# A change to a kernel

A Trainium2 kernel in raw Bass. Each change is traced through the code before it is run; then its result is given, and at the end why.

## The inputs

From the reference program:

~~~python
kernel_name = 'mk_gnn_resnorm_d1_gnn_r64_0eac73'
_drawn_inputs = setup_inputs
def setup_inputs(seed: int=0):
    np.random.seed(seed)
    _w = jnp.asarray
    def _rec_inputs():
        import jax
        import jax.numpy as jnp
        _gk = jax.random.key(seed)
        x = -0.000202 + 1 * jax.random.normal(jax.random.fold_in(_gk, 1), (100000, 128), jnp.float32)
        src = jax.random.randint(jax.random.fold_in(_gk, 2), (50000,), 0, 100000, jnp.int32)
        dst = jnp.minimum((100000 * jax.random.uniform(jax.random.fold_in(_gk, 3), (50000,)) ** 2.0).astype(jnp.int32), 99999)
        _o = jnp.argsort(dst, stable=True)
        src = src[_o]
        dst = dst[_o]
        return (x, src, dst)
    x, src, dst = _rec_inputs()
    def _L0_gnn_setup():
        import jax, jax.numpy as jnp
        import numpy as np
        N_NODES = 50000
        N_EDGES = 12500
        IN_CH = 128
        OUT_CH = 128
        key = jax.random.key(seed)
        k1, k2, k3, k4 = jax.random.split(key, 4)
        x = jax.random.normal(k1, (N_NODES, IN_CH), dtype=jnp.float32)
        edge_index = jax.random.randint(k2, (2, N_EDGES), 0, N_NODES, dtype=jnp.int64)
        W = jax.random.normal(k3, (OUT_CH, IN_CH), dtype=jnp.float32) / np.sqrt(IN_CH)
        b = jax.random.normal(k4, (OUT_CH,), dtype=jnp.float32) * 0.01
        agg_weight = jnp.ones((1,), dtype=jnp.float32)
        return {'x': x, 'edge_index': edge_index, 'W': W, 'b': b, 'agg_weight': agg_weight}
    _L0_gnn_all = _L0_gnn_setup()
    _L0_gnn_in = {k: v for k, v in _L0_gnn_all.items() if k in ('W', 'b', 'agg_weight')}
    del _L0_gnn_all
    return {'x': x, 'src': src, 'dst': dst, 'L0_gnn_W': _L0_gnn_in['W'], 'L0_gnn_b': _L0_gnn_in['b'], 'L0_gnn_agg_weight': _L0_gnn_in['agg_weight']}
def setup_inputs(seed=0):
    import zlib
    import numpy as np
    out = dict(_drawn_inputs(seed))
    spreads = {}
    factors = {'L0_gnn_b': 8.0}
    for name, (base, spread) in spreads.items():
        noise = np.random.default_rng([zlib.crc32(name.encode()), seed]).standard_normal(out[name].shape)
        drawn = base * np.exp(spread * noise) if base else spread * noise
        out[name] = jnp.asarray(drawn.astype(out[name].dtype))
    for name, factor in factors.items():
        out[name] = (out[name] * factor).astype(out[name].dtype)
    return out
~~~

## The kernel

This version passes the check below. Parts that the changes do not touch are left out, as marked.

~~~python
import concourse.bass as bass
from concourse import mybir
from contextlib import ExitStack
def gnn_resnorm_kernel(nc, x, src, dst, W, b, agg_weight, hi_scratch, place_scratch, out, most=128):
    f32, i32 = mybir.dt.float32, mybir.dt.int32
    bf16, f16, f32r = mybir.dt.bfloat16, mybir.dt.float16, mybir.dt.float32r
    ALU, ACT, AX = mybir.AluOpType, mybir.ActivationFunctionType, mybir.AxisListType.X
    P = 128
    N, D = x.shape
    E = src.shape[0]
    GN = 4 * P
    G = N // GN
    PL = (N - G * GN) // 4
    GA = G + 1
    SPAN_G, LISTS = 8, 17
    SPAN_N = SPAN_G * GN
    SPAN_BITS = 12
    PERIODS = -(-GA // SPAN_G)
    TAIL = 144
    FIRST = [-(-SPAN_N * k // LISTS) for k in range(LISTS + 1)]
    NB = LISTS * (PERIODS - 1) + sum(FIRST[k] < (GA - (PERIODS - 1) * SPAN_G) * GN for k in range(LISTS))
    WIN = [(FIRST[k] - TAIL) % GN for k in range(LISTS)]
    WIDTH = [FIRST[k + 1] - FIRST[k] + TAIL for k in range(LISTS)]
    SW = max(WIDTH) + max(WIDTH) % 2
    TAIL_FROM = SPAN_N - LISTS * TAIL
    CLASS = [[k for k in range(LISTS) if max(FIRST[k] - TAIL, 0) // GN == u] for u in range(SPAN_G)]
    CLASS_OF = [next(u for u in range(SPAN_G) if k in CLASS[u]) for k in range(LISTS)]
    LAST_IN = [[k for k in range(LISTS) if (FIRST[k + 1] - 1) // GN == u] for u in range(SPAN_G)]
    PARTS = []
# ... lines 30 to 36 left out
    LO = 16
    LO_BITS = 4
    HI = 56
    NS = HI * LO // 2
    C = -(-E // P)
    BC = 16
    HC = BC // 2
    B = -(-C // BC)
    CA = B * BC
    KB = 4
    BY_PE = [10] * (B - 3) + [13, BC, C - (B - 1) * BC]
    SCATTERS = C - sum(BY_PE)
    PAD = 1 << 17
    FULL = 1 << 30
    RING = 8
    R = 8
    RO = 4
    RX = 2
    XR = 1
    EPS = 1e-5
    assert NS > NB and 1 << SPAN_BITS == SPAN_N and 1 << LO_BITS == LO and CA <= KB * P and GN == 512 and NB <= 512 and N <= 1 << 17
    ctx = ExitStack()
    with ctx:
        def sb(name, shape, dt=f32):
            return ctx.enter_context(nc.sbuf_tensor(name, shape, dt))
        def sem(name):
            return ctx.enter_context(nc.semaphore(name))
        def at_least(eng, s, count):
            if not isinstance(count, int) or count > 0:
                eng.wait_ge(s, count)
        ones = sb("ones", [P, P])
        ident = sb("ident", [P, P])
        earlier = sb("earlier", [P, P])
# ... lines 70 to 75 left out
        part = sb("part", [P, 1])
# ... lines 77 to 137 left out
        tab1, tab2 = turned[:, 0:NB], turned[:, NB:2 * NB]
        emp, low4 = (turned[:, i * NB:(i + 1) * NB].bitcast(i32) for i in (2, 3))
        tabi = sb("tabi", [P, NB], i32)
        tabq = sb("tabq", [P, NB], i32)
        table = sb("table", [P, NB, 2], i32)
        xg = sb("xg", [P, RX, LISTS, D])
        with ExitStack() as sorting:
            def sort_sb(name, shape, dt):
                return sorting.enter_context(nc.sbuf_tensor(name, shape, dt))
# ... lines 147 to 160 left out
        def halves(tile, ring):
            return tile[:].rearrange("p r k d -> p (r k d)").bitcast(bf16).rearrange(
                "p (r k d two) -> p r k d two", r=ring, k=LISTS, two=2)
# ... lines 164 to 168 left out
        rstd = sb("rstd", [P, R, 4])
        shift = sb("shift", [P, R, 4])
# ... lines 171 to 183 left out
        bank = [ctx.enter_context(nc.psum_tensor(f"bank{i}", [P, 512], f32)) for i in range(8)]
        TABLES = bank[0:2]
        PREFIX = bank[2:4]
        SORT = bank[4:6]
        SAME = bank[6:8]
        AGG, OUT, DEG = bank[0:2], bank[2:4] + bank[6:8], bank[4:6]
# ... lines 190 to 196 left out
        s_bp = sem("s_bp")
# ... lines 198 to 215 left out
        s_dec1 = sem("s_dec1")
        s_dec2 = sem("s_dec2")
# ... lines 218 to 236 left out
        s_place = sem("s_place")
        s_clean = sem("s_clean")
        s_idx = sem("s_idx")
        s_first = [sem(f"s_first{i}") for i in range(RX)]
        s_rest = [[sem(f"s_rest{i}_{u}") for u in range(SPAN_G)] for i in range(RX)]
        s_x = [sem(f"s_x{i}") for i in range(R)]
        s_st = [sem(f"s_st{i}") for i in range(R)]
        s_sel = sem("s_sel")
        s_upper = sem("s_upper")
# ... lines 246 to 248 left out
        s_aggc = sem("s_aggc")
        s_degc = sem("s_degc")
        s_zeroed = sem("s_zeroed")
        s_out = sem("s_out")
        s_h = sem("s_h")
        s_stats = sem("s_stats")
        s_std = sem("s_std")
        s_rstd = sem("s_rstd")
        s_y = sem("s_y")
        z_seed = sem("z_seed")
        z_init = sem("z_init")
        z_xg = sem("z_xg")
        z_hg = sem("z_hg")
        z_pT = sem("z_pT")
        z_xgT = sem("z_xgT")
        z_msg_ps = sem("z_msg_ps")
        z_eq = sem("z_eq")
        z_msg = sem("z_msg")
        z_comb = sem("z_comb")
# ... lines 268 to 277 left out
        def lagging(first, second):
            for k in range(B):
                first(k, k % 2, lambda lo, hi, k=k: second(k - 1, 1 - k % 2, lo, hi) if k else None)
            second(B - 1, (B - 1) % 2, 0, BY_PE[B - 1])
        def part_of(k, quarter):
            if k == 0:
                return 0, 0
            cuts = (0, BY_PE[k - 1] // 4, BY_PE[k - 1] // 2, BY_PE[k - 1])
            return cuts[quarter], cuts[quarter + 1]
        def hi_of(k, i):
            return oh_hi[:, k, i // 2, :, i % 2]
        def lo_of(k, i):
            return oh_lo[:, k, i // 2, :, i % 2]
        def before_tile(k, i):
            return sum(BY_PE[:k]) + i
        def rounds(stages):
            for i in range(GA + max(lag for _, lag in stages)):
                for stage, lag in stages:
                    g = i - lag
                    if 0 <= g < GA:
                        stage(g, g % R, g // R, g // SPAN_G, g // SPAN_G % RX, g // SPAN_G // RX)
        assert R % SPAN_G == 0 and max(WIDTH) <= GN
        block = ctx.enter_context(nc.Block())
        @block.sync
        def _(sp):
# ... lines 303 to 319 left out
            def load_rows(k):
                at_least(sp, s_hiT, k - 1)
                for half in range(2):
                    first = (2 * k + half) * (HC * P)
                    sp.dma_start(hi_row[half * 64:half * 64 + 64, k % 2], hi_scratch[first:first + HC * P].rearrange(
                        "(o n) -> o n", o=1).broadcast_to([64, HC * P])).then_inc(s_hrow[k % 2], 16)
# ... lines 326 to 340 left out
            with sp.If(flag):
# ... lines 342 to 345 left out
                def pass_group(g, rows, p):
                    sp.wait_ge(z_store, g * 16 + 16)
                    sp.dma_start(h[0:p, 0], rows).then_inc(z_h, 16)
                    sp.wait_ge(z_norm, g + 1)
                    sp.dma_start(rows, h[0:p, 0]).then_inc(z_store, 16)
                with sp.Fori(0, G) as g:
                    pass_group(g, out[bass.ds(g * GN, GN), :].rearrange("(p j) d -> p j d", j=4), P)
                pass_group(G, out[G * GN:N, :].rearrange("(p j) d -> p j d", j=4), PL)
                sp.wait_ge(z_store, G * 16 + 32)
            with sp.Else():
                sp.wait_ge(s_place, C - SCATTERS)
                def load(g, u, n, period, m, mn):
                    at_least(sp, s_h, g - R + 1)
                    if g == G:
                        sp.dma_start(xt[0:PL, u], x[G * GN:N, :].rearrange("(p j) d -> p j d", j=4)).then_inc(s_x[u], 16)
                    else:
                        sp.dma_start(xt[:, u], x[bass.ds(g * GN, GN), :].rearrange("(p j) d -> p j d", j=4)
                                     ).then_inc(s_x[u], 16)
                def store(g, u, n, period, m, mn):
                    sp.wait_ge(s_y, 4 * g + 4)
                    if g == G:
                        sp.dma_start(out[G * GN:N, :].rearrange("(p j) d -> p j d", j=4), y[0:PL, u]).then_inc(s_st[u], 16)
                    else:
                        sp.dma_start(out[bass.ds(g * GN, GN), :].rearrange("(p j) d -> p j d", j=4), y[:, u]
                                     ).then_inc(s_st[u], 16)
                rounds([(load, 0), (store, 7)])
                for u in range(R):
                    sp.wait_ge(s_st[u], 16 * len(range(u, GA, R)))
        @block.gpsimd
        def _(pool):
# ... lines 376 to 381 left out
            nc.gpsimd.iota(part[:], [[0, 1]], base=0, channel_multiplier=1,
                           allow_small_or_imprecise_dtypes=True).then_inc(s_const, 1)
            pool.wait_ge(s_made, 1)
            nc.gpsimd.affine_select(out=ident[:], in_=ones[:], compare_op=ALU.is_equal, fill=0.0, base=0,
                                    pattern=[[-1, P]], channel_multiplier=1).then_inc(s_const, 1)
# ... lines 387 to 395 left out
            nc.gpsimd.memset(guard[:], float(P)).then_inc(s_made, 1)
            pool.wait_ge(s_made, 2)
            nc.gpsimd.affine_select(out=guard[:], in_=guard[:], compare_op=ALU.is_equal, fill=0.0, base=-2 * NB,
                                    pattern=[[1, LO]], channel_multiplier=LO).then_inc(s_const, 1)
# ... lines 400 to 404 left out
            nc.gpsimd.memset(before_now[:], 0.0).then_inc(s_const, 1)
            pool.wait_ge(s_const, 14)
            pool.wait_ge(s_cvt, 6)
            nc.gpsimd.tensor_copy(src_idx[:], src_col[:]).then_inc(z_init, 1)
            nc.gpsimd.tensor_copy(dst_idx[:], dst_col[:]).then_inc(z_init, 1)
            pool.wait_ge(s_blanked, 16)
            for k in range(B - 1):
                pool.wait_ge(s_row, k + 1)
                pool.nop(nofuse=True)
                for i in range(BY_PE[k], BC):
                    nc.gpsimd.indirect_dma_start(
                        out=place_scratch, out_offset=bass.IndirectOffsetOnAxis(ap=place_row[:, k, i:i + 1], axis=0),
                        in_=word_col[:, k * BC + i], in_offset=None).then_inc(s_scatter, 16)
            pool.wait_ge(s_over, 1)
            flag = pool.value_load(over[0:1, 0:1], min_val=0, max_val=1)
            last_node = pool.to_reg(N - 1)
            with pool.If(flag):
                pool.wait_ge(s_place, C - SCATTERS)
                nc.gpsimd.memset(xg1[:], 0.0).then_inc(z_init, 1)
                nc.gpsimd.memset(hg[:], 0.0).then_inc(z_init, 1)
                pool.wait_ge(z_seed, 16)
                pool.wait_ge(z_init, 4)
                with pool.Fori(0, C) as c:
                    pool.wait_ge(z_now, 2 * c + 2)
                    pool.nop(nofuse=True)
                    nc.gpsimd.indirect_dma_start(
                        out=xg1[:], out_offset=None, in_=x, in_offset=bass.IndirectOffsetOnAxis(ap=now_dst[:], axis=0),
                        bounds_check=last_node, oob_is_err=False).then_inc(z_xg, 16)
                    nc.gpsimd.indirect_dma_start(
                        out=hg[:], out_offset=None, in_=out, in_offset=bass.IndirectOffsetOnAxis(ap=now_src[:], axis=0),
                        bounds_check=last_node, oob_is_err=False).then_inc(z_hg, 16)
                    pool.wait_ge(z_hnew, c + 1)
                    pool.nop(nofuse=True)
                    nc.gpsimd.indirect_dma_start(
                        out=out, out_offset=bass.IndirectOffsetOnAxis(ap=widx[:], axis=0), in_=msg[:], in_offset=None,
                        bounds_check=last_node, oob_is_err=False).then_inc(z_scat, 16)
                    pool.wait_ge(z_scat, c * 16 + 16)
                    pool.nop(nofuse=True)
            with pool.Else():
                pool.wait_ge(s_clean, 1)
                def gather(g, u, n, period, m, mn):
                    if g == 0:
                        pool.wait_ge(s_idx, 1)
                        pool.nop(nofuse=True)
                    elif g == RX * SPAN_G:
                        pool.wait_ge(s_idx, 2)
                    mine = LAST_IN[u % SPAN_G]
                    if g == GA - 1:
                        mine = [k for k in range(mine[0], LISTS) if period * LISTS + k < NB]
                    for turn, k in enumerate(mine):
                        if period >= RX:
                            if turn == 0 or k not in LAST_IN[u % SPAN_G]:
                                pool.wait_ge(s_sum, (period - RX) * SPAN_G + (FIRST[k + 1] - 1) // GN + 1)
                            elif turn == 1:
                                at_least(pool, s_out, g - RX * SPAN_G - 1)
                            pool.nop(nofuse=True)
                        nc.gpsimd.indirect_dma_start(
                            out=xg[:, m, k], out_offset=None, in_=x,
                            in_offset=bass.IndirectOffsetOnAxis(ap=table[:, period * LISTS + k, 0:1], axis=0)
                            ).then_inc(s_rest[m][CLASS_OF[k]] if k else s_first[m], 16)
                rounds([(gather, 0)])
        @block.tensor
        def _(pe):
# ... lines 468 to 470 left out
            def turn_rows(to, rows):
                for k in range(KB):
                    last = nc.tensor.transpose(to[:, k * P:(k + 1) * P], rows[:, k, :], ident[:])
                last.then_inc(s_cols, 1)
# ... lines 475 to 495 left out
            def count(k, q, place_some):
                hot = lambda i: oh_hiT[:, q, i % HC * P:(i % HC + 1) * P]
                before = lambda i: before_now[:, q, i // HC, i % HC * LO:(i % HC + 1) * LO]
                def counted(half):
                    return PREFIX[q][half * 64:half * 64 + HI, 0:(HC + 1) * LO]
                def prefix():
                    at_least(pe, s_bnow, 2 * (k - 1))
                    for i in range(HC):
                        left = HC - i
                        for half in range(2):
                            nc.tensor.matmul(counted(half)[:, (i + 1) * LO:].rearrange("h (c l) -> h c l", l=LO),
                                             hi_of(k, half * HC + i),
                                             lo_of(k, half * HC + i).unsqueeze(1).broadcast_to([P, left, LO]),
                                             start=(i == 0), stop=False, skip_group_check=True)
# ... lines 510 to 523 left out
                def same(c):
# ... lines 525 to 528 left out
                    for j in range(4):
                        for both in (c, c + 1):
# ... lines 531 to 534 left out
                            if j == 3:
                                last.then_inc(s_same, 1)
                def add(c):
                    pe.wait_ge(s_samec, k * 4 + (c + 1))
                    for j, i in enumerate(tiles_of(c)):
                        ranks = SORT[q][:, i * LO:(i + 1) * LO]
                        nc.tensor.matmul(ranks, hot(i), before(i), start=True, stop=False, skip_group_check=True)
                        last = nc.tensor.matmul(ranks, same_hi[:, c, j], lo_of(k, i), start=False, stop=True,
                                                skip_group_check=True)
                    return last
# ... lines 545 to 564 left out
                add(2)
                add(3).then_inc(s_q, 1)
                place_some(*part_of(k, 2))
            def place(k, q, lo, hi):
                for i in range(lo, hi):
                    no = before_tile(k, i)
                    pe.wait_ge(s_oh, 2 * no + 2)
                    pe.wait_ge(s_oh2, no + 1)
                    for w, hot in ((0, oh_s1[:, no % RING]), (1, oh_s2[:, no % RING])):
                        last = nc.tensor.matmul(TABLES[w][:, 0:NB], hot, oh_t[:, no % RING], start=(no == 0),
                                                stop=False, skip_group_check=True)
                    last.then_inc(s_place, 1)
            lagging(count, place)
            pe.wait_ge(s_samec, 4 * B)
            for _ in range(64):
                nc.tensor.matmul(SAME[0][:], ident_bf[:], not_earlier[:].rearrange("p c e -> p (c e)"),
                                 start=True, stop=True, skip_group_check=True)
            pe.wait_ge(s_over, 1)
            flag = pe.value_load(over[0:1, 0:1], min_val=0, max_val=1)
            with pe.If(flag):
                pe.wait_ge(s_dec1, 1)
                pe.wait_ge(s_dec2, 1)
                with pe.Fori(0, C) as c:
                    pe.wait_ge(z_xg, 16 * c + 16)
                    nc.tensor.transpose(pT, xg1[:], ident[:]).then_inc(z_pT, 1)
                    pe.wait_ge(z_xgT, 2 * c + 2)
                    nc.tensor.matmul(pR, ones[:], diag[:], start=True, stop=True)
                    nc.tensor.matmul(pM, xgT[:], wT[:], start=True, stop=True).then_inc(z_msg_ps, 1)
                    pe.wait_ge(z_msg, c + 1)
                    pe.wait_ge(z_eq, c + 1)
                    nc.tensor.matmul(pC, eq[:], msg[:], start=True, stop=True).then_inc(z_comb, 1)
            with pe.Else():
                pe.wait_ge(s_dec1, 1)
                pe.wait_ge(s_dec2, 1)
                def lists_of(g):
                    period = g // SPAN_G
                    return [((period + k // LISTS) % RX, (period + k // LISTS) % XR, k % LISTS, slice(lo, hi), slice(at, at + hi - lo))
                            for k, lo, hi, at in PARTS[g % SPAN_G] if period * LISTS + k < NB]
                def aggregate(g, u, n, period, m, mn):
                    last_group = g == GA - 1
                    q = u % 2
                    pe.wait_ge(s_lower, min(g + 2, GA) if u % SPAN_G == SPAN_G - 1 else g + 1)
                    if u % SPAN_G < SPAN_G - 1:
                        pe.wait_ge(s_sel, min(NB, LISTS * period + sum(len(c) for c in CLASS[:u % SPAN_G + 1])))
                    elif last_group:
                        pe.wait_ge(s_sel, LISTS * period + LISTS)
                    else:
                        pe.wait_ge(s_sel, LISTS * period + LISTS + 1)
                    lists = lists_of(g)
                    at_least(pe, s_aggc, g - 1)
# ... lines 615 to 622 left out
                    if q == 1:
# ... lines 624 to 631 left out
                        last.then_inc(s_agg, 2)
                def project(g, u, n, period, m, mn):
                    pe.wait_ge(s_aggc, g + 1)
                    nodes = [slice(j * P, (j + 1) * P) for j in range(4)]
# ... lines 636 to 649 left out
        def _(dve):
            step_no = [0]
            def after(ins):
                step_no[0] += 1
                ins.then_inc(s_bp, 1)
                dve.wait_ge(s_bp, step_no[0])
            V = nc.vector
            LSR, LSL, AND, OR, XOR = (ALU.logical_shift_right, ALU.logical_shift_left, ALU.bitwise_and,
# ... lines 658 to 669 left out
            after(V.tensor_scalar(e1[:], e1[:], float(TAIL_FROM), None, ALU.is_ge))
            V.scalar_tensor_tensor(turn[:, 2], e2[:], 2.0, e1[:], ALU.mult, ALU.add).then_inc(s_rows, 1)
            V.tensor_copy(hi_rows[:], e0[:]).then_inc(s_hi_rows, 1)
            dve.wait_ge(s_cols, 2)
# ... lines 674 to 685 left out
            def first_hots(k):
                dve.wait_ge(s_hrow[k], 32)
                V.tensor_scalar(oh_hiT[:, k], hi_row[:, k], part_half[:], None, ALU.is_equal).then_inc(s_hiT, 1)
# ... lines 689 to 693 left out
            heads, tails = (counts[:].rearrange("h (c two) -> h c two", two=2)[:, :, i] for i in range(2))
            V.scalar_tensor_tensor(excess[:], heads, -float(P), tails, ALU.add, ALU.add).then_inc(s_excess, 1)
            V.tensor_scalar(word1[:], e2[:], FULL, None, OR).then_inc(s_rows, 1)
            V.tensor_scalar(chunk[:], bucket[:], SPAN_BITS, None, LSR)
            V.tensor_scalar(e0[:], pos[:], GN - 1, 16, AND, LSL)
            after(V.tensor_scalar(e1[:], dst_rows[:], 15, 25, AND, LSL))
            V.tensor_copy(turn[:, 0], chunk[:])
            after(V.tensor_scalar(e0[:], e0[:], FULL, None, OR))
            V.tensor_tensor(word2[:], e0[:], e1[:], OR).then_inc(s_rows, 1)
            V.tensor_copy(turn[:, 3], src_rows[:]).then_inc(s_rows, 1)
            V.tensor_copy(turn[:, 4], dst_rows[:]).then_inc(s_rows, 1)
# ... lines 705 to 716 left out
            after(V.reciprocal(ratio_col[:, 0:early], w1_col[:, 0:early]))
            V.tensor_tensor(ratio_col[:, 0:early], w2_col[:, 0:early], ratio_col[:, 0:early], ALU.mult).then_inc(s_ratio, 1)
            dve.wait_ge(s_spilled, 16)
            origins = origin[0:HI].rearrange("h (c two) -> h c two", two=2)
            V.tensor_copy(origins[:, :, 0], spilled[:]).then_inc(s_origin, 1)
            V.tensor_tensor(origins[:, :, 1], spilled[:], heads, ALU.add).then_inc(s_origin, 1)
            after(V.tensor_tensor(head_end[:], spilled[:], heads, ALU.add))
            after(V.tensor_reduce(most_hi[:], head_end[:], AX, ALU.max))
            V.tensor_scalar(most_wide[:], ones[0:HI], most_hi[:], None, ALU.mult).then_inc(s_mx, 1)
            after(V.tensor_scalar(baw[:], b_bc[:], aw[:], None, ALU.mult))
            after(V.tensor_copy(b_parts[:, 0], baw[:]))
# ... lines 728 to 738 left out
            def rank(k, q, hots_some):
# ... lines 740 to 749 left out
                V.tensor_tensor(own[:].rearrange("p (c two) l -> p c two l", two=2),
                                SORT[q][:, 0:BC * LO].rearrange("p (c two l) -> p c two l", two=2, l=LO),
                                oh_lo[:, k].rearrange("p c l two -> p c two l"), ALU.mult).then_inc(s_own, 1)
                dve.wait_ge(s_own, k + 1)
                V.tensor_reduce(place_at[:], own[:], AX, ALU.add).then_inc(s_place_at, 1)
                dve.wait_ge(s_place_at, k + 1)
                V.tensor_scalar(beyond[:], place_at[:], float(P), float(P), ALU.is_ge, ALU.mult).then_inc(s_beyond, 1)
                dve.wait_ge(s_beyond, k + 1)
                V.scalar_tensor_tensor(slot[:, q], place_at[:], float(2 * P - 1), beyond[:], ALU.min, ALU.subtract
# ... lines 759 to 768 left out
                if k < B - 1:
# ... lines 770 to 772 left out
                    dve.wait_ge(s_linear, k + 1)
                    V.scalar_tensor_tensor(place_row[:, k], linear[:], keep[:], dump[:, k], ALU.mult, ALU.add).then_inc(s_row, 1)
            def spread(k, q, lo, hi):
                dve.wait_ge(s_slot, 2 * k + 2)
                for i in range(lo, hi):
                    no = before_tile(k, i)
                    at_least(dve, s_place, no - RING + 1)
                    V.tensor_scalar(oh_s1[:, no % RING], iota_nb[:, 0:P], slot[:, q, i:i + 1],
                                    w1_col[:, k * BC + i:k * BC + i + 1], ALU.is_equal, ALU.mult).then_inc(s_oh, 1)
                    V.tensor_scalar(oh_t[:, no % RING], iota_nb[:], t_now[:, q, i:i + 1], None, ALU.is_equal).then_inc(s_oh, 1)
            lagging(rank, spread)
            dve.wait_ge(s_over, 1)
            flag = dve.value_load(over[0:1, 0:1], min_val=0, max_val=1)
            dve.wait_ge(s_place, C - SCATTERS)
            dve.wait_ge(s_scattered, 16)
            i1, i2 = tab1.bitcast(i32), tab2.bitcast(i32)
            other1, other2 = (scattered[:, :, w].bitcast(i32) for w in range(2))
            V.tensor_tensor(i1, TABLES[0][:, 0:NB].bitcast(i32), other1, OR).then_inc(s_dec1, 1)
            dve.wait_ge(s_dec1, 1)
            dve.wait_ge(s_dec2, 1)
            def decode(lo, hi):
                c = slice(lo, hi)
                after(V.tensor_tensor(i2[:, c], i2[:, c], other2[:, c], OR))
                V.tensor_scalar(emp[:, c], i1[:, c], FULL, FULL, XOR, AND)
                V.tensor_scalar(low4[:, c], i2[:, c], 15 << 25, 25, AND, LSR)
                after(V.tensor_scalar(tabi[:, c], i1[:, c], 8191 << 16, 12, AND, LSR))
                after(V.tensor_tensor(low4[:, c], low4[:, c], tabi[:, c], OR))
                after(V.tensor_scalar(tabi[:, c], emp[:, c], 30, None, LSR))
                after(V.scalar_tensor_tensor(table[:, c, 0], tabi[:, c], part[:], low4[:, c], ALU.mult, ALU.add))
                after(V.tensor_scalar(emp[:, c], emp[:, c], 20, None, LSR))
                after(V.tensor_scalar(tabq[:, c], i2[:, c], (GN - 1) << 16, 16, AND, LSR))
                return V.tensor_tensor(table[:, c, 1], tabq[:, c], emp[:, c], OR)
            head = LISTS * RX
            decode(0, head).then_inc(s_idx, 1)
            with dve.If(flag):
                dve.wait_ge(z_init, 4)
                with dve.Fori(0, C) as c:
                    mine = src_col[:, bass.ds(c, 1)]
                    V.tensor_copy(now_dst[:], dst_idx[:, bass.ds(c, 1)]).then_inc(z_now, 1)
                    V.tensor_copy(now_src[:], src_idx[:, bass.ds(c, 1)]).then_inc(z_now, 1)
                    dve.wait_ge(z_pT, c + 1)
                    V.tensor_copy(xgT[:], pT).then_inc(z_xgT, 1)
                    V.tensor_scalar(diag[:], ident[:], mine, None, ALU.mult).then_inc(z_xgT, 1)
                    dve.wait_ge(z_msg_ps, c + 1)
                    V.tensor_tensor(msg[:], pM, baw[:], ALU.add).then_inc(z_msg, 1)
                    V.tensor_scalar(eq[:], pR, mine, None, ALU.is_equal).then_inc(z_eq, 1)
                    dve.wait_ge(z_eq, c + 1)
                    V.scalar_tensor_tensor(junk[:], eq[:], 1.0, earlier[:], ALU.mult, ALU.mult,
                                           accum_out=cnt[:]).then_inc(z_cnt, 1)
                    dve.wait_ge(z_cnt, 3 * c + 1)
                    V.tensor_scalar(skip[:], cnt[:], 1.0, float(1 << 20), ALU.min, ALU.mult).then_inc(z_cnt, 1)
                    dve.wait_ge(z_cnt, 3 * c + 2)
                    V.tensor_tensor(widx[:], skip[:], mine, ALU.add).then_inc(z_cnt, 1)
                    dve.wait_ge(z_comb, c + 1)
                    dve.wait_ge(z_hg, 16 * c + 16)
                    dve.wait_ge(z_cnt, 3 * c + 3)
                    V.tensor_tensor(msg[:], pC, hg[:], ALU.add).then_inc(z_hnew, 1)
                def layernorm(p, g):
                    dve.wait_ge(z_h, 16 * g + 16)
                    hh, qq = h[0:p, 0], xt[0:p, 0]
                    V.tensor_reduce(st[0:p, 0, :], hh, AX, ALU.add).then_inc(z_var, 1)
                    dve.wait_ge(z_var, 5 * g + 1)
                    V.tensor_scalar(st[0:p, 1, :], st[0:p, 0, :], 1.0 / D, None, ALU.mult).then_inc(z_var, 1)
                    dve.wait_ge(z_var, 5 * g + 2)
                    V.tensor_tensor(hh, hh, st[0:p, 1, :].unsqueeze(2).broadcast_to([p, 4, D]), ALU.subtract
                                    ).then_inc(z_var, 1)
                    dve.wait_ge(z_var, 5 * g + 3)
                    V.tensor_tensor(qq, hh, hh, ALU.mult).then_inc(z_sq, 1)
                    dve.wait_ge(z_sq, g + 1)
                    V.tensor_reduce(st[0:p, 2, :], qq, AX, ALU.add).then_inc(z_var, 1)
                    dve.wait_ge(z_var, 5 * g + 4)
                    V.tensor_scalar(st[0:p, 0, :], st[0:p, 2, :], 1.0 / D, EPS, ALU.mult, ALU.add).then_inc(z_var, 1)
                    dve.wait_ge(z_std, 2 * g + 1)
                    V.reciprocal(st[0:p, 2, :], st[0:p, 3, :]).then_inc(z_std, 1)
                    dve.wait_ge(z_std, 2 * g + 2)
                    V.tensor_tensor(hh, hh, st[0:p, 2, :].unsqueeze(2).broadcast_to([p, 4, D]), ALU.mult
                                    ).then_inc(z_norm, 1)
                with dve.Fori(0, G) as g:
                    layernorm(P, g)
                layernorm(PL, G)
            with dve.Else():
                decode(head, NB).then_inc(s_idx, 1)
                def select(g, u, n, period, m, mn):
                    if g == 0 or g == RX * SPAN_G:
                        dve.wait_ge(s_idx, 1 + period // RX)
                    at_least(dve, s_agg, g - (XR * SPAN_G - 2))
                    mine = [k for k in CLASS[u % SPAN_G] if period * LISTS + k < NB]
                    lists = slice(mine[0], mine[-1] + 1)
                    if u % SPAN_G == 0:
                        dve.wait_ge(s_first[m], 16 * mn + 16)
                    dve.wait_ge(s_rest[m][u % SPAN_G], 16 * mn * len([k for k in CLASS[u % SPAN_G] if k]) + 16 * len([k for k in mine if k]))
                    V.tensor_tensor(rest[:, m % XR, lists], xg[:, m, lists], top[:, m, lists, :, 1], ALU.subtract).then_inc(s_upper, 1)
                    for k in mine:
                        V.tensor_scalar(sel[:, m % XR, k, 0:WIDTH[k]], iota_win[:, WIN[k]:WIN[k] + WIDTH[k]],
                                        table[:, period * LISTS + k, 1:2], None, ALU.is_equal).then_inc(s_sel, 1)
                    dve.wait_ge(s_upper, g + 1)
                    V.tensor_tensor(xl[:, m % XR, lists], rest[:, m % XR, lists], middle[:, m % XR, lists, :, 1], ALU.subtract).then_inc(s_lower, 1)
                def add_x(g, u, n, period, m, mn):
                    dve.wait_ge(s_out, g + 1)
                    dve.wait_ge(s_x[u], 16 * n + 16)
                    at_least(dve, s_y, 4 * g - 4 * R + 4)
                    V.tensor_tensor(h[:, u].rearrange("p j d -> p (j d)"), OUT[u % RO][:],
                                    xt[:, u].rearrange("p j d -> p (j d)"), ALU.add).then_inc(s_h, 1)
                def moments(g, u, n, period, m, mn):
                    dve.wait_ge(s_h, g + 1)
                    for j in range(0, 4, 2):
                        V.bn_stats(stats[:, u, j:j + 2].rearrange("p two f -> p (two f)"),
                                   h[:, u, j:j + 2].rearrange("p two d -> p d two")).then_inc(s_stats, 1)
                def invert(g, u, n, period, m, mn):
                    if u % 2:
                        dve.wait_ge(s_std, g // 2 + 1)
                        V.reciprocal(rstd[:, u - 1:u + 1], std[:, u - 1:u + 1]).then_inc(s_rstd, 1)
                def recentre(g, u, n, period, m, mn):
                    if u % 2:
                        dve.wait_ge(s_rstd, g // 2 * 2 + 1)
                        V.scalar_tensor_tensor(shift[:, u - 1:u + 1], stats[:, u - 1:u + 1, :, 1], -1.0, rstd[:, u - 1:u + 1],
                                               ALU.mult, ALU.mult).then_inc(s_rstd, 1)
                def one(stage, g):
                    if 0 <= g < GA:
                        stage(g, g % R, g // R, g // SPAN_G, g // SPAN_G % RX, g // SPAN_G // RX)
                lead = lambda g: min(6, 4 + g // 4)
                for g in range(lead(0)):
                    one(select, g)
                for g in range(GA + 1):
                    one(add_x, g)
                    for ahead in range(g + lead(g), g + 1 + lead(g + 1)):
                        one(select, ahead)
                    one(moments, g)
                    one(invert, g - 1)
                    one(recentre, g - 1)
        @block.scalar
        def _(act):
            act.wait_ge(s_made, 1)
            nc.scalar.activation(xg[:].rearrange("p r k d -> p (r k) d"), ones[:].unsqueeze(1).broadcast_to([P, RX * LISTS, D]),
                                 ACT.Copy, scale=0.0).then_inc(s_clean, 1)
            act.wait_ge(s_cols, 1)
            nc.scalar.activation(wT[:], bank[7][:, 0:P], ACT.Copy, scale=aw[:]).then_inc(s_cvt, 1)
            for turned_back, (column, turned) in enumerate(((w1_col, bank[3]), (w2_col, bank[2]), (t_col[:], bank[0]),
                                                            (src_col[:], bank[6]), (dst_col[:], bank[1]))):
                act.wait_ge(s_cols, 4 + turned_back)
                nc.scalar.copy(column, turned[:]).then_inc(s_cvt, 1)
            def clip(k, q, scale_some):
                def before(half):
                    rows = slice(half * 64, half * 64 + HI)
                    act.wait_ge(s_prefix, 2 * k + half + 1)
                    at_least(act, s_q, k - 1)
                    nc.scalar.copy(before_now[rows, q, half], PREFIX[q][rows, 0:(HC + 1) * LO]).then_inc(s_bnow, 1)
                def same(c):
                    act.wait_ge(s_same, k * 4 + (c + 1))
                    nc.scalar.activation(same_hi[:, c].rearrange("p j e -> p (j e)"), SAME[c % 2][:], ACT.Relu
                                         ).then_inc(s_samec, 1)
# ... lines 924 to 931 left out
                scale_some(*part_of(k, 2))
            def second_word(k, q, lo, hi):
                act.wait_ge(s_ratio, 1 if k < 4 else 2)
                for i in range(lo, hi):
                    no = before_tile(k, i)
                    act.wait_ge(s_oh, 2 * no + 1)
                    at_least(act, s_place, no - RING + 1)
                    nc.scalar.activation(oh_s2[:, no % RING], oh_s1[:, no % RING], ACT.Copy, scale=ratio_col[:, k * BC + i:k * BC + i + 1]
                                         ).then_inc(s_oh2, 1)
            lagging(clip, second_word)
            act.wait_ge(s_place, C - SCATTERS)
            nc.scalar.copy(tab2, TABLES[1][:, 0:NB]).then_inc(s_dec2, 1)
            act.wait_ge(s_over, 1)
            flag = act.value_load(over[0:1, 0:1], min_val=0, max_val=1)
            with act.If(flag):
                def root(p, g):
                    act.wait_ge(z_var, 5 * g + 5)
                    nc.scalar.activation(st[0:p, 3, :], st[0:p, 0, :], ACT.Sqrt).then_inc(z_std, 1)
                with act.Fori(0, G) as g:
                    root(P, g)
                root(PL, G)
            with act.Else():
                def keep_sums(g, u, n, period, m, mn):
                    act.wait_ge(s_sum, g + 1)
                    at_least(act, s_out, g - 3)
                    nc.scalar.copy(aggT[:, u % RO], AGG[u % 2][:]).then_inc(s_aggc, 1)
                    if u % 2:
                        act.wait_ge(s_agg, g + 1)
                        nc.scalar.copy(deg[0:64, g // 2 % 2], DEG[g // 2 % 2][0:64]).then_inc(s_degc, 1)
                def spread_of(g, u, n, period, m, mn):
                    if u % 2:
                        act.wait_ge(s_stats, 2 * g + 2)
                        nc.scalar.activation(std[:, u - 1:u + 1], stats[:, u - 1:u + 1, :, 2], ACT.Sqrt, bias=eps[:],
                                             scale=1.0 / D).then_inc(s_std, 1)
                def normalise(g, u, n, period, m, mn):
                    act.wait_ge(s_rstd, g // 2 * 2 + 2)
                    at_least(act, s_st[u], 16 * n)
                    for j in range(4):
                        nc.scalar.activation(y[:, u, j], h[:, u, j], ACT.Identity, bias=shift[:, u, j:j + 1],
                                             scale=rstd[:, u, j:j + 1]).then_inc(s_y, 1)
                rounds([(keep_sums, 0), (spread_of, 3), (normalise, 5)])
_INS = ['x', 'src', 'dst', 'L0_gnn_W', 'L0_gnn_b', 'L0_gnn_agg_weight']
def kernel(**inputs):
    import numpy as _np
    import concourse.bacc as _bacc
    from concourse import mybir as _mybir
    from concourse.bass_utils import run_bass_kernel_spmd as _run
    nc = _bacc.Bacc("TRN2", target_bir_lowering=False, num_devices=1)
    arrays, args = {}, []
    for name in _INS:
        a = _np.ascontiguousarray(inputs[name])
        arrays[f"in_{name}"] = a
        args.append(nc.dram_tensor(f"in_{name}", a.shape, _mybir.dt.from_np(a.dtype), kind="ExternalInput").ap())
    slots = 4 * 128 * 128
    args.append(nc.dram_tensor("hi_scratch", (slots,), _mybir.dt.bfloat16, kind="Internal").ap())
    args.append(nc.dram_tensor("place_scratch", (128 * (441 + 400), 2), _mybir.dt.float32, kind="Internal").ap())
    args.append(nc.dram_tensor("out_0", inputs['x'].shape, _mybir.dt.float32, kind="ExternalOutput").ap())
    gnn_resnorm_kernel(nc, *args)
    r = _run(nc, [arrays], core_ids=[0])
    return r.results[0]["out_0"]
~~~

## The check

Each version is built for the chip and then run in the instruction-level simulator with its race detector on. The run must end, and the outputs must be finite and agree with the reference within bounds. A version can fail by a data race, a semaphore race, a deadlock, NaN or inf, wrong values, a read of memory that it has not written, or a refusal by the build. The simulator fills memory that was never written with NaN and refuses most reads of bytes that still belong to an earlier tile. The race detector takes semaphore waits and drains, with what follows from them, as order. Queue order serves between TensorE's matmuls and transposes, except in the row-tile case below; on another engine it does not order a compute instruction's write after an earlier compute instruction's read, whatever the distance. It also counts as data races, when nothing orders them, two engines on one PSUM bank and 32-partition quadrant, reads included; two matmuls from different row tiles of one tiling mode into one bank and quadrant; and two Pool instructions in which different Q7 cores both read or both write the same 16 partitions, the cores being counted from each operand's start partition. A wait on an engine's compute instruction covers its earlier compute instructions. Most reads of SBUF or PSUM bytes last written under another tensor's name are refused, padding included.

## Change 1, to the kernel above

~~~diff
--- before.py
+++ after.py
@@ -53,6 +53,7 @@
     RO = 4
     RX = 2
     XR = 1
+    SHARED = GA - 4
     EPS = 1e-5
     assert NS > NB and 1 << SPAN_BITS == SPAN_N and 1 << LO_BITS == LO and CA <= KB * P and GN == 512 and NB <= 512 and N <= 1 << 17
     ctx = ExitStack()
@@ -255,6 +256,7 @@
         s_std = sem("s_std")
         s_rstd = sem("s_rstd")
         s_y = sem("s_y")
+        s_y2 = sem("s_y2")
         z_seed = sem("z_seed")
         z_init = sem("z_init")
         z_xg = sem("z_xg")
@@ -290,6 +292,8 @@
             return oh_lo[:, k, i // 2, :, i % 2]
         def before_tile(k, i):
             return sum(BY_PE[:k]) + i
+        def normalised(g):
+            return 4 * min(g + 1, SHARED) + 2 * max(g + 1 - SHARED, 0)
         def rounds(stages):
             for i in range(GA + max(lag for _, lag in stages)):
                 for stage, lag in stages:
@@ -362,7 +366,9 @@
                         sp.dma_start(xt[:, u], x[bass.ds(g * GN, GN), :].rearrange("(p j) d -> p j d", j=4)
                                      ).then_inc(s_x[u], 16)
                 def store(g, u, n, period, m, mn):
-                    sp.wait_ge(s_y, 4 * g + 4)
+                    sp.wait_ge(s_y, normalised(g))
+                    if g >= SHARED:
+                        sp.wait_ge(s_y2, 2 * (g - SHARED) + 2)
                     if g == G:
                         sp.dma_start(out[G * GN:N, :].rearrange("(p j) d -> p j d", j=4), y[0:PL, u]).then_inc(s_st[u], 16)
                     else:
@@ -447,7 +453,7 @@
                         pool.wait_ge(s_idx, 1)
                         pool.nop(nofuse=True)
                     elif g == RX * SPAN_G:
-                        pool.wait_ge(s_idx, 2)
+                        pool.wait_ge(s_idx, 3)
                     mine = LAST_IN[u % SPAN_G]
                     if g == GA - 1:
                         mine = [k for k in range(mine[0], LISTS) if period * LISTS + k < NB]
@@ -787,23 +793,26 @@
             dve.wait_ge(s_scattered, 16)
             i1, i2 = tab1.bitcast(i32), tab2.bitcast(i32)
             other1, other2 = (scattered[:, :, w].bitcast(i32) for w in range(2))
-            V.tensor_tensor(i1, TABLES[0][:, 0:NB].bitcast(i32), other1, OR).then_inc(s_dec1, 1)
-            dve.wait_ge(s_dec1, 1)
-            dve.wait_ge(s_dec2, 1)
-            def decode(lo, hi):
-                c = slice(lo, hi)
-                after(V.tensor_tensor(i2[:, c], i2[:, c], other2[:, c], OR))
+            head = LISTS * RX
+            def rows_of(c):
                 V.tensor_scalar(emp[:, c], i1[:, c], FULL, FULL, XOR, AND)
                 V.tensor_scalar(low4[:, c], i2[:, c], 15 << 25, 25, AND, LSR)
                 after(V.tensor_scalar(tabi[:, c], i1[:, c], 8191 << 16, 12, AND, LSR))
+                V.tensor_scalar(tabq[:, c], emp[:, c], 30, None, LSR)
                 after(V.tensor_tensor(low4[:, c], low4[:, c], tabi[:, c], OR))
-                after(V.tensor_scalar(tabi[:, c], emp[:, c], 30, None, LSR))
-                after(V.scalar_tensor_tensor(table[:, c, 0], tabi[:, c], part[:], low4[:, c], ALU.mult, ALU.add))
-                after(V.tensor_scalar(emp[:, c], emp[:, c], 20, None, LSR))
+                return V.scalar_tensor_tensor(table[:, c, 0], tabq[:, c], part[:], low4[:, c], ALU.mult, ALU.add)
+            def places_of(c):
+                V.tensor_scalar(emp[:, c], emp[:, c], 20, None, LSR)
                 after(V.tensor_scalar(tabq[:, c], i2[:, c], (GN - 1) << 16, 16, AND, LSR))
                 return V.tensor_tensor(table[:, c, 1], tabq[:, c], emp[:, c], OR)
-            head = LISTS * RX
-            decode(0, head).then_inc(s_idx, 1)
+            ahead, behind = slice(0, head), slice(head, NB)
+            V.tensor_tensor(i1[:, ahead], TABLES[0][:, ahead].bitcast(i32), other1[:, ahead], OR)
+            after(V.tensor_tensor(i2[:, ahead], TABLES[1][:, ahead].bitcast(i32), other2[:, ahead], OR))
+            rows_of(ahead).then_inc(s_idx, 1)
+            V.tensor_tensor(i1[:, behind], TABLES[0][:, behind].bitcast(i32), other1[:, behind], OR).then_inc(s_dec1, 1)
+            places_of(ahead).then_inc(s_idx, 1)
+            dve.wait_ge(s_dec1, 1)
+            dve.wait_ge(s_dec2, 1)
             with dve.If(flag):
                 dve.wait_ge(z_init, 4)
                 with dve.Fori(0, C) as c:
@@ -851,10 +860,12 @@
                     layernorm(P, g)
                 layernorm(PL, G)
             with dve.Else():
-                decode(head, NB).then_inc(s_idx, 1)
+                after(V.tensor_tensor(i2[:, behind], i2[:, behind], other2[:, behind], OR))
+                rows_of(behind)
+                places_of(behind).then_inc(s_idx, 1)
                 def select(g, u, n, period, m, mn):
                     if g == 0 or g == RX * SPAN_G:
-                        dve.wait_ge(s_idx, 1 + period // RX)
+                        dve.wait_ge(s_idx, 2 + period // RX)
                     at_least(dve, s_agg, g - (XR * SPAN_G - 2))
                     mine = [k for k in CLASS[u % SPAN_G] if period * LISTS + k < NB]
                     lists = slice(mine[0], mine[-1] + 1)
@@ -890,16 +901,30 @@
                 def one(stage, g):
                     if 0 <= g < GA:
                         stage(g, g % R, g // R, g // SPAN_G, g // SPAN_G % RX, g // SPAN_G // RX)
-                lead = lambda g: min(6, 4 + g // 4)
+                def share(g, u, n, period, m, mn):
+                    dve.wait_ge(s_rstd, g // 2 * 2 + 2)
+                    dve.wait_ge(s_st[u], 16 * n)
+                    for j in range(2, 4):
+                        V.tensor_scalar(y[:, u, j], h[:, u, j], rstd[:, u, j:j + 1], shift[:, u, j:j + 1], ALU.mult, ALU.add
+                                        ).then_inc(s_y2, 1)
+                lead = lambda g: min(6, 4 + g // 4) if g < GA - 16 else 5 if g < GA - 10 else 4
                 for g in range(lead(0)):
                     one(select, g)
                 for g in range(GA + 1):
+                    last_rounds = g > SHARED
+                    if last_rounds:
+                        one(invert, g - 1)
+                        one(recentre, g - 1)
                     one(add_x, g)
                     for ahead in range(g + lead(g), g + 1 + lead(g + 1)):
                         one(select, ahead)
                     one(moments, g)
-                    one(invert, g - 1)
-                    one(recentre, g - 1)
+                    if not last_rounds:
+                        one(invert, g - 1)
+                        one(recentre, g - 1)
+                    if g >= GA - 1:
+                        one(share, 2 * g - GA - 2)
+                        one(share, 2 * g - GA - 1)
         @block.scalar
         def _(act):
             act.wait_ge(s_made, 1)
@@ -940,7 +965,7 @@
                                          ).then_inc(s_oh2, 1)
             lagging(clip, second_word)
             act.wait_ge(s_place, C - SCATTERS)
-            nc.scalar.copy(tab2, TABLES[1][:, 0:NB]).then_inc(s_dec2, 1)
+            nc.scalar.copy(tab2[:, LISTS * RX:NB], TABLES[1][:, LISTS * RX:NB]).then_inc(s_dec2, 1)
             act.wait_ge(s_over, 1)
             flag = act.value_load(over[0:1, 0:1], min_val=0, max_val=1)
             with act.If(flag):
@@ -966,10 +991,10 @@
                 def normalise(g, u, n, period, m, mn):
                     act.wait_ge(s_rstd, g // 2 * 2 + 2)
                     at_least(act, s_st[u], 16 * n)
-                    for j in range(4):
+                    for j in range(4 if g < SHARED else 2):
                         nc.scalar.activation(y[:, u, j], h[:, u, j], ACT.Identity, bias=shift[:, u, j:j + 1],
                                              scale=rstd[:, u, j:j + 1]).then_inc(s_y, 1)
-                rounds([(keep_sums, 0), (spread_of, 3), (normalise, 5)])
+                rounds([(keep_sums, 0), (spread_of, 3), (normalise, 6)])
 _INS = ['x', 'src', 'dst', 'L0_gnn_W', 'L0_gnn_b', 'L0_gnn_agg_weight']
 def kernel(**inputs):
     import numpy as _np
~~~

### Trace

1. The diff in order.
   - `SHARED = GA - 4`, semaphore `s_y2` and helper `normalised(g)` are added.
   - sync `store` waits for `s_y` at `normalised(g)`, and for `s_y2` when `g >= SHARED`.
   - gpsimd `gather` waits for `s_idx` at 3 instead of 2 at g = `RX * SPAN_G`.
   - vector: `decode` becomes `rows_of` and `places_of`. The ORs of `i1`/`i2` are split into `ahead` and `behind` columns, and vector now reads `TABLES[1]`. This touches `emp`, `low4`, `tabi`, `tabq`, `table`, `s_idx`, `s_dec1` and `s_bp`.
   - vector Else: `behind` is decoded there, and `select` waits for `s_idx` at `2 + period // RX`. `share` writes `y[:, u, 2:4]`, `lead` is changed, and `invert`/`recentre` move for the last rounds.
   - scalar: `tab2` is copied only for columns `LISTS * RX:NB`.
   - scalar `normalise` does two `j` from `SHARED` on, and its lag goes from 5 to 6.

2. Constants. N = 100000 and GN = 512 give G = 195, GA = 196, PL = 40 and SHARED = 192. SPAN_G = 8 gives PERIODS = 25. The last period holds 4 groups, or 2048 nodes, and FIRST[8] = 1928 while FIRST[9] = 2169, so 9 lists are there. NB = 17*24 + 9 = 417, head = 34, `ahead` = columns 0:34 and `behind` = 34:417. C = 391.

3. Store counts. `normalised(191)` = 768 and `normalised(192)` = 770, with `s_y2` ≥ 2. `normalised(195)` = 768 + 8 = 776, with `s_y2` ≥ 8. Scalar makes 4 increments for each group up to 191 and 2 for each of 192..195, which is 776 in all. `share` makes 2 for each of four groups, which is 8. Each semaphore has one incrementing engine, so these counts match.

4. Which groups does `share` get? At g = 195, 2g - GA - 2 = 192 and 2g - GA - 1 = 193. At g = 196 they are 194 and 195. Each group is served once.
   - `share(193)` needs `s_rstd` ≥ 2*96 + 2 = 194. `recentre(193)` runs at g = 194, since `last_rounds` is true for g > 192, and it brings the count to 194.
   - For 195 the need is 196, and `recentre(195)` runs at the head of g = 196, before `share(194)`.
   - `invert(193)` needs `s_std` ≥ 97, from scalar's `spread_of(193)`, whose `s_stats` need of 388 is filled by `moments(193)` at g = 193. No cycle arises.
   - At the switch, g = 192 still does `invert(191)` at its tail and g = 193 begins with `invert(192)`, an even u that does nothing. Nothing is skipped or repeated.

5. Do `share` and `normalise` clash? Scalar writes `y[:, u, 0:2]` and vector writes `y[:, u, 2:4]`, which are disjoint bytes. Vector waits for `s_st[u]` at 16*n before reusing the slot: group 192 has u = 0 and n = 24, so it waits for 24 earlier stores. Both engines only read `h`. Slots of `h` for groups 188..195 are not written again, since `add_x` ends at 195. `add_x(195)` needs `s_y` ≥ 780 - 32 + 4 = 752, all from groups before SHARED. Operands are SBUF f32 with [P, 1] scalars of one dtype, which is legal.

6. `lead` changes. It is 6 up to g = 179, 5 up to 185, then 4. At g = 179 the range is (185, 185), empty, and at g = 185 it is (190, 190), empty. At g = 186 it is (190, 191), so no group is selected twice or dropped. `select(g')` needs `s_agg` ≥ g' - 6; with lead ≤ 6 that is at most g, and `add_x(g)` already waits for `s_out` at g + 1. `aggregate(g)` needs at most `s_lower` g + 2, so a lead of 4 suffices. How `s_out` is filled lies in left-out lines of `project`, whose printed waits are untouched.

7. `s_idx` numbering. Vector makes increment 1 after `rows_of(ahead)`, 2 after `places_of(ahead)` and 3 after `places_of(behind)`. Gather needs only `table[..., 0]`, so 1 serves for g = 0 and 3 at g = 16. `select` needs 2 at g = 0 and 2 + 2 // 2 = 3 at g = 16. Columns 0:34 serve periods 0 and 1. Gather reads element 0 of each pair while vector writes element 1, so those bytes are apart.

8. Now the PSUM reads. Scalar runs `act.wait_ge(s_place, C - SCATTERS)` and then `nc.scalar.copy(tab2[:, LISTS * RX:NB], TABLES[1][:, LISTS * RX:NB]).then_inc(s_dec2, 1)`. Vector waits for the same `s_place` count and for `s_scattered` at 16, then runs `after(V.tensor_tensor(i2[:, ahead], TABLES[1][:, ahead].bitcast(i32), other2[:, ahead], OR))`. `TABLES[1]` is `bank[1]`, and both instructions cover all 128 partitions of it. Does anything order them?
   - Scalar before vector: scalar's signal is `s_dec2`. Vector's `dve.wait_ge(s_dec2, 1)` now stands after `places_of(ahead)`, behind the new read.
   - Vector before scalar: after `lagging(clip, second_word)` scalar waits only for `s_place`, raised by PE. Vector's first signals after the read are `s_bp`, `s_idx` and `s_dec1`, none of which scalar waits for before its copy.
   - `s_scattered` comes from a DMA whose issue is in left-out lines; no printed line ties it to scalar's copy.

   Before the change vector read only bank 0 here and scalar only bank 1, so the two kept apart. The Trainium skill's PSUM page says that two engines on one bank and quadrant collide even when both read and even at disjoint columns. Columns 0:34 against 34:417 are therefore no protection, and the check counts this as a data race.

9. A second place: `tabq`. In `rows_of`, `V.tensor_scalar(tabq[:, c], emp[:, c], 30, None, LSR)` is covered by the following `after(low4 ...)`, and `V.scalar_tensor_tensor(table[:, c, 0], tabq[:, c], part[:], ...)` then reads `tabq`. This last one is no longer inside `after`; it only raises `s_idx`.
   - For `ahead`, the next vector instructions are the `i1[:, behind]` OR, the `emp` shift, and `after(V.tensor_scalar(tabq[:, c], i2[:, c], ...))`. That last writes the same `tabq` columns. No vector wait stands between the read and the write.
   - For `behind`, `rows_of(behind)` and `places_of(behind)` follow each other with one `emp` instruction between and again no wait.
   - By the check's rule, queue order on this engine does not order a write after an earlier read. The old code used `tabi` for this multiplier and wrapped its reader in `after`. This is another unordered pair.

10. The other hazards of the decode close. The `i1[:, ahead]` write is covered by the `after` on `i2[:, ahead]`. The in-place `emp >> 20` follows the read by `emp >> 30`, and `after(low4 ...)` stands between. `tabi` and `low4` of `ahead` are not rewritten, as `behind` has other columns. `i1[:, behind]` is read only after `dve.wait_ge(s_dec1, 1)`, and `i2[:, behind]` only after `s_dec2`. PE's reuse of banks 0 and 1 waits for `s_dec1` and `s_dec2`, and `s_dec1` follows the vector reads of both banks.

11. Weighing. Values, counts and progress come out right on paper, so wrong values or a hang are unlikely. Two unordered pairs remain: vector and scalar both reading PSUM bank 1 after one `s_place` count, and the write of `tabq` after its unwaited reader. The bank conflict is met first. The `tabq` pair follows a few instructions later and rests entirely on printed lines. The forecast is a data race.

Verdict before the run: it fails with a data race (chance of passing: 4 in 100).

### Result

The version failed with a data race.

~~~text
PsumBankConflict: PSUM bank conflict (core 0): DVE READ(bank1) and the earlier Activation READ(bank1) both use PSUM bank 1, partitions 0-31, and nothing orders them: the earlier instruction is Activation instruction #414 and engine DVE is only synchronized with Activation instructions through #413.
Prior Instruction I-18544 : ACT TensorCopy wait:S[s_place]>=256 out=[dt.float32@turn_set+451:[[2560, 128], [1, 383]]] in=[dt.float32@bank1_set+34:[[512, 128], [1, 383]]]  update:S[s_dec2]++1
Current Instruction I-14015 : DVE TensorTensor out=[dt.int32@turn_set+417:[[2560, 128], [1, 34]]] in=[dt.int32@bank1_set:[[512, 128], [1, 34]], dt.int32@scattered_set+1:[[834, 128], [2, 34]]] op=AluOpType.bitwise_or  update:S[s_bp]++1
~~~

## Trying a fix

Step 8 found it: I-14015 is vector's `ahead` OR on bank 1, and I-18544 (Activation #414) is scalar's `tab2` copy. Scalar's copy must wait for `s_idx` at 1, which leaves vector's early decode undelayed. Step 9's `tabq` overwrite is mended with `tabi`.

~~~diff
--- before.py
+++ after.py
@@ -804,6 +804,6 @@
             def places_of(c):
                 V.tensor_scalar(emp[:, c], emp[:, c], 20, None, LSR)
-                after(V.tensor_scalar(tabq[:, c], i2[:, c], (GN - 1) << 16, 16, AND, LSR))
-                return V.tensor_tensor(table[:, c, 1], tabq[:, c], emp[:, c], OR)
+                after(V.tensor_scalar(tabi[:, c], i2[:, c], (GN - 1) << 16, 16, AND, LSR))
+                return V.tensor_tensor(table[:, c, 1], tabi[:, c], emp[:, c], OR)
             ahead, behind = slice(0, head), slice(head, NB)
             V.tensor_tensor(i1[:, ahead], TABLES[0][:, ahead].bitcast(i32), other1[:, ahead], OR)
@@ -966,4 +966,5 @@
             lagging(clip, second_word)
             act.wait_ge(s_place, C - SCATTERS)
+            act.wait_ge(s_idx, 1)
             nc.scalar.copy(tab2[:, LISTS * RX:NB], TABLES[1][:, LISTS * RX:NB]).then_inc(s_dec2, 1)
             act.wait_ge(s_over, 1)
~~~

The first `s_idx` increment follows vector's bank 1 read, so the copy comes after it. Vector waits for `s_dec2` only later, so no printed cycle arises. The only earlier reader of `tabi` is inside `after`, so its reuse is ordered and `tabq` is written once per column. The remaining risk is a race in the changed tail, such as `share` or the moved `invert`; its printed counts close, though left-out lines of `project` matter. Chance of passing: 85 in 100.

The patched version passed the check.

The run confirms the two hunks together; the patched version was not run on a chip. The new wait cures the bank conflict. The `tabi` hunk was not tested alone, so the need for it is not proven. `s_idx` reaches 1 only after all of `rows_of(ahead)`, so scalar's copy gives up its overlap with that row decode. A signal on the `i2[:, ahead]` read itself would order the pair without that. In place of the new wait, vector's wait for `s_dec2` before that read would also order it; with both waits neither engine could go on.

## Why change 1 failed

The deciding rule, in the check above and on the Trainium skill's PSUM page, is that two engines may not use one bank and quadrant unordered, reads included. A run on a chip could go wrong: the page measured ScalarE-read with VectorE-read on one bank and quadrant at the same time raising `PSUM_COLLISION` and returning wrong data.

The trace in hindsight. Step 8 decided it. The result settles its doubt about the unseen `s_scattered` DMA: it does not order the pair.

Step 9 is false in one detail: "it only raises `s_idx`" holds for `rows_of(ahead)`, while `rows_of(behind)` raises nothing. Its second fault, the `tabq` rewrite after an unwaited reader, is likely real but was never reported, as the bank conflict stopped the check first. The patched version does not have it: `places_of` writes `tabi`, whose last reader is inside `after(...)`.

Step 6 is inexact on `lead`: `min(6, 4 + g // 4)` gives 4 for g = 0..3 and 5 for g = 4..7, so it is 6 only from g = 8 to 179; its bound of 6 holds. It also left the filling of `s_out` to unprinted lines.

To carry over. When part of a PSUM bank's evacuation moves to a second engine, check that a wait orders the two engines' accesses to that bank wherever they share a 32-partition quadrant; splitting the columns does not separate them. When a scratch tile is reused, check that its last reader is waited for before the next write.
